# A change to a kernel

A Trainium2 kernel in raw Bass. Each change is traced through the code before it is run; then its result is given, and at the end why.

## The inputs

From the reference program:

~~~python
kernel_name = 'mk_flamingo_gated_d1_seqx_r4_c52ec3'
~~~

The reference program's inputs, by name, type and shape:

~~~text
x: float32 [32, 128, 256]
ctx_1024: float32 [32, 128, 256]
g_xattn: float32 [1]
g_ffn: float32 [1]
L0_xattn_wq_w: float32 [256, 256]
L0_xattn_wq_b: float32 [256]
L0_xattn_wk_w: float32 [256, 256]
L0_xattn_wk_b: float32 [256]
L0_xattn_wv_w: float32 [256, 256]
L0_xattn_wv_b: float32 [256]
L0_xattn_fo_w: float32 [256, 256]
L0_xattn_fo_b: float32 [256]
L0_ffn_weight: float32 [256, 256]
~~~

## The kernel

This version passes the check below. Parts that the changes do not touch are left out, as marked.

~~~python
from contextlib import ExitStack
import concourse.bass as bass
from concourse import mybir
F32 = mybir.dt.float32
F32R = mybir.dt.float32r
ALU = mybir.AluOpType
ACT = mybir.ActivationFunctionType
AX_X = mybir.AxisListType.X
P = 128
HEADS = 16
GROUP = 4
MASKED = -1e30
LN_EPS = 1e-5
TERNARY_EPS = 1e-5
LAG = dict(ln1=0, turn=1, project=5, score=13, value=14, out=20, x1t=21, ffn=22)
CHUNKS = ((0, 1), (2, 3), (4,), (5,))
FIRST = LAG["score"]
AHEAD = 2
C_AHEAD = 2
SLOTS = 26
FREE = 16
SHARED = (*range(14, 27), 28)
ROOMY = 24
TWIN = 27
SLOW = 26
def gated_block(nc, x, ctx, g_xattn, g_ffn, wq, bq, wk, bk, wv, bv, wo, bo, wf, out, q_dram, k_dram, v_dram,
                attn_dram):
    B, L, D = x.shape
    HD = D // HEADS
    KC = D // P
    NT = B
    NG = NT // GROUP
    N = GROUP * L
    SQ = 4
    R = N // 8
    HV = HD + 1
    assert L == P and D == KC * P and HD == 16 and HEADS == 16 and NT % GROUP == 0 and R == 64
    STEPS = NT + LAG["ffn"] + 1
    OPENED = FIRST - LAG["turn"]
    with ExitStack() as es:
        def sb(name, shape, dt=F32):
            return es.enter_context(nc.sbuf_tensor(name, shape, dt))
        def ps(name):
            return es.enter_context(nc.psum_tensor(name, [P, 512], F32))
        def sem(name):
            return es.enter_context(nc.semaphore(name))
        def sems(name, n):
            return [sem(f"{name}{i}") for i in range(n)]
        x_all = sb("x_all", [P, SLOTS, D])
        c_in = sb("c_in", [P, 4, D])
        xn = sb("xn", [P, 4, D])
        xc_t = sb("xc_t", [P, 2, 2, 2 * KC, N], F32R)
        x1_t = sb("x1_t", [P, 2, 2, KC * L], F32R)
        nat = sb("nat", [P, 6, N])
        q_z = sb("q_z", [P, 2, 2, HEADS, R])
        k_z = sb("k_z", [P, 2, GROUP, HEADS, R])
        v_z = sb("v_z", [P, 2, GROUP, HV, R])
        shifted = sb("shifted", [P, 2, 256])
        probs_t = sb("probs_t", [P, 2, 16, 2, HEADS])
        row_max = sb("row_max", [P, 16])
        recip = sb("recip", [P, 16])
        attn = sb("attn", [P, 256])
        attn_t = sb("attn_t", [P, 2, HEADS, R])
        attn_in = sb("attn_in", [P, 2, KC, N])
        stats1 = sb("stats1", [P, 8, 6])
        mv1 = sb("mv1", [P, 8, 2])
        var1 = sb("var1", [P, 8])
        rstd1 = sb("rstd1", [P, 8])
        mr1 = sb("mr1", [P, 8])
        base1 = sb("base1", [P, 8])
        stats2 = sb("stats2", [P, 2, 6])
        mv2 = sb("mv2", [P, 2, 2])
        var2 = sb("var2", [P, 2])
        rstd2 = sb("rstd2", [P, 2])
        gain2 = sb("gain2", [P, 8])
        neg_half = sb("neg_half", [P, 4])
        ident = sb("ident", [P, P])
        in_class = sb("in_class", [P, 8])
        is_low = sb("is_low", [P, 1])
        half_bias = sb("half_bias", [P, 2])
        wq_t = sb("wq_t", [P, 2, KC, D], F32R)
        wk_t = sb("wk_t", [P, 2, KC, D], F32R)
        wv_t = sb("wv_t", [P, 2, KC, D], F32R)
        wo_t = sb("wo_t", [P, KC * D])
        wf_t = sb("wf_t", [P, KC * D], F32R)
        wt = sb("wt", [P, KC * D])
        bo_gated = sb("bo_gated", [P, D])
        bias_col = sb("bias_col", [P, 3 * KC])
        gates = sb("gates", [P, 2])
        gates_t = sb("gates_t", [P, 2])
        scal = sb("scal", [P, 8])
        p_tr = ps("p_tr")
        p_proj = [ps("p_proj0"), ps("p_proj1")]
        p_score = ps("p_score")
        p_tx = ps("p_tx")
        p_value = ps("p_value")
        p_out = ps("p_out")
        p_ffn = ps("p_ffn")
        p_turn = p_tx[:, 0:256]
        p_abs = p_score[:, 256:257]
        w_loaded = sems("w_loaded", 5)
        bias_loaded = [sem("k_bias_loaded"), sem("v_bias_loaded"), sem("q_bias_loaded")]
        gates_loaded = sem("gates_loaded")
        x_loaded = sems("x_loaded", 8)
        c_loaded = sems("c_loaded", 4)
        y_stored = sems("y_stored", 4)
        nat_written = [sem("k_written"), sem("v_written"), sem("q_written")]
        q_stacked = sems("q_stacked", 2)
        k_stacked = sems("k_stacked", 2)
        v_stacked = sems("v_stacked", 2)
        attn_written = sem("attn_written")
        attn_loaded = sems("attn_loaded", 2)
        q_zeroed = sem("q_zeroed")
        k_zeroed = sems("k_zeroed", 2)
        v_zeroed = sems("v_zeroed", 2)
        v_ones = sems("v_ones", 2)
        const_ready = sem("const_ready")
        ones_ready = sem("ones_ready")
        q_bias_scaled = sem("q_bias_scaled")
        is_low_ready = sem("is_low_ready")
        masks_ready = sem("masks_ready")
        warmed = sem("warmed")
        wo_ordered = sem("wo_ordered")
        w_transposed = sem("w_transposed")
        w_hi = sem("w_hi")
        abs_summed = sem("abs_summed")
        abs_total = sem("abs_total")
        setup_chain = sem("setup_chain")
        w_ready = sem("w_ready")
        wf_ready = sem("wf_ready")
        gates_tanh = sem("gates_tanh")
        bo_ready = sem("bo_ready")
        stats1_done = sem("stats1_done")
        mv1_done = sem("mv1_done")
        var1_done = sem("var1_done")
        rstd1_done = sem("rstd1_done")
        mr1_done = sem("mr1_done")
        base1_done = sem("base1_done")
        stats2_done = sem("stats2_done")
        mv2_done = sem("mv2_done")
        var2_done = sem("var2_done")
        rstd2_done = sem("rstd2_done")
        gain2_done = sem("gain2_done")
        mean_ready = sem("mean_ready")
        wt_ready = sem("wt_ready")
        wt_meant = sem("wt_meant")
        xn_ready = sem("xn_ready")
# ... lines 148 to 152 left out
        projected = sem("projected")
        nat_ready = sem("nat_ready")
        scored = sem("scored")
        max_done = sem("max_done")
        shift_done = sem("shift_done")
        probs_turned = sem("probs_turned")
        exp_done = sem("exp_done")
        value_done = sem("value_done")
        recip_done = sem("recip_done")
        attn_kept = sem("attn_kept")
        attn_turned = sem("attn_turned")
        out_done = sem("out_done")
        x1_ready = sem("x1_ready")
        x1_turned = sem("x1_turned")
        x1_hi = sem("x1_hi")
        x1_lo = sem("x1_lo")
        ffn_done = sem("ffn_done")
        y_ready = sem("y_ready")
        y_scaled = sem("y_scaled")
        y_added = sem("y_added")
        weights = [wk, wv, wq, wo, wf]
        w_raw = [attn_t[:, i // 2, 8 * (i % 2):8 * (i % 2) + 8, :].rearrange("p i r -> p (i r)").rearrange(
            "p (c d) -> p c d", c=KC) for i in range(4)]
        w_raw.append(attn_in[:, 0, 0, :].rearrange("p (c d) -> p c d", c=KC))
        wo_raw = attn_in[:, 0, 1, :].rearrange("p (c d) -> p c d", c=KC)
        w_bank = [p_out, p_ffn, p_value, p_out, p_ffn]
        bo_row = attn
        y_part = xn[:, 0:2, :]
        mean_row = attn_in[:, 1, 0, 0:P]
        ones_f = shifted[:, 0, 0:P]
        q_scale = float(HD) ** -0.5
        KINDS = ((wk_t, 1.0, KC, True), (wv_t, 1.0, KC, False), (wq_t, q_scale, 0, True))
        PAIRS = (("c", 0), ("c", 2), ("c", 4), ("x", 0), ("x", 2), ("c", 6), ("x", 4), ("x", 6))
        PLACES = ((0, 0), (0, 1), (0, 2), (0, 3), (0, 4), (0, 5), (1, 0), (1, 1), (1, 2), (1, 3), (1, 4), (1, 5))
        def place(g, c):
            return PLACES.index((g, c)) if g < 2 else 6 * g + c
        def pair_bank(j):
            return (p_tr, p_score, p_tx)[j % 3]
        def tr_bank(t):
            return {8: p_tx, 10: p_value, 11: p_out}.get(t, p_tr)
        def turns(t):
            return 1 + PAIRS.index(("x", t // 2 * 2)) if t < 8 else t + 1
        def c_turns(t):
            return 1 + PAIRS.index(("c", t // 2 * 2)) if t < 8 else t + 1
        def head_minor(w):
            return w.rearrange("p (c i d) -> p c d i", c=KC, i=HEADS)
        def scratch(dram, g):
            if dram is attn_dram:
                return dram[g:g + 1, :, :].rearrange("a p m -> (a p m)")
            n = NT // 2 // NG
            return dram[n * g:n * g + n, :, :, :].rearrange("a m p r -> (a m p r)")
        def chunk_rows(dram, g, c):
            return scratch(dram, g).rearrange("(k c p r) -> c p k r", k=8, c=KC, r=R)[c, :, :, :]
        def class_rows(dram, g, first, n):
            return scratch(dram, g).rearrange("(n f) -> n f", n=P)[first:first + n, :]
        def row(g, u, sq, x, s2):
            return 16 * sq + 8 * x + 4 * s2 + u if g < NG - 1 else 16 * u + 4 * sq + 2 * x + s2
        def x1t_bank(o):
            if o < FREE:
                return p_tx[:, 256:512]
            return p_score[:, 0:256] if o >= TWIN and o % 2 == 1 else p_proj[0][:, 0:256]
        def x1_at(o, part):
            if o < ROOMY:
                return x1_t[:, o % 2, part, :]
            return xc_t[:, 0, 0, o % 4, part * KC * L:(part + 1) * KC * L]
        def ffn_bank(f):
            return (p_proj[1] if f >= FREE and f % 2 == 1 else p_ffn)[:, 0:D]
        def x1t_of(s):
            o = at(s, "x1t")
            if o is None or o == NT - 1:
                return ()
            return (NT - 2, NT - 1) if o == NT - 2 else (o,)
        def biased(s):
            return max(0, min(NT, s - 1, s - 14 if s < 20 else 6 + 2 * (s - 19)))
        def wait_y(engine, f):
            if f in SHARED:
                engine.wait_ge(y_added, SHARED.index(f) + 1)
            else:
                engine.wait_ge(y_ready, f + 1 - sum(1 for n in SHARED if n < f))
        def wait_products(engine, f):
            if f in SHARED:
                engine.wait_ge(y_scaled, SHARED.index(f) + 1)
            else:
                wait_y(engine, f)
        def at(s, stage):
            n = s - LAG[stage]
            if stage in ("x1t", "ffn") and n >= SLOW:
                n = n - 1 if n > SLOW else NT
            return n if 0 <= n < NT else None
        def begun(s, stage):
            return max(0, min(NT, s - LAG[stage] + 1))
        block = es.enter_context(nc.Block())
        @block.sync
        def _(sp):
            def load_x(t):
                if t >= 8:
                    sp.wait_ge(xn_ready, t - 7)
                if t >= SLOTS:
                    sp.wait_ge(y_stored[(t - SLOTS) % 4], 16 * ((t - SLOTS) // 4 + 1))
                sp.dma_start(x_all[:, t % SLOTS, :], x[t, :, :]).then_inc(x_loaded[t % 8], 16)
            def load_c(t):
                if t >= 4:
                    sp.wait_ge(xc_turned, c_turns(t - 4))
                sp.dma_start(c_in[:, t % 4, :], ctx[t, :, :]).then_inc(c_loaded[t % 4], 16)
            def load_weight(i):
                sp.dma_start(w_raw[i], weights[i].rearrange("(c p) d -> p c d", p=P)).then_inc(w_loaded[i], 16)
            def load_bias(i):
                for c in range(KC):
                    b = (bk, bv, bq)[i]
                    if KINDS[i][3]:
                        col = b.rearrange("(i c d a) -> c d i a", c=KC, i=HEADS, a=1)[c, :, :, :]
                    else:
                        col = b[c * P:c * P + P].rearrange("(p a) -> p a", a=1)
                    sp.dma_start(bias_col[:, KC * i + c:KC * i + c + 1], col,
                                 allow_slow_non_contiguous=True).then_inc(bias_loaded[i], 16)
            def load_gates():
                sp.dma_start(bo_row[:, :], bo.rearrange("(a d) -> a d", a=1).to_broadcast([P, D])
                             ).then_inc(gates_loaded, 16)
                for i, g in enumerate((g_xattn, g_ffn)):
                    sp.dma_start(gates[:, i:i + 1],
                                 g.rearrange("(a d) -> a d", a=1).to_broadcast([P, 1])).then_inc(gates_loaded, 16)
            def read_q(g):
                sp.wait_ge(nat_written[2], 32 * (g + 1))
                if g >= 2:
                    sp.wait_ge(scored, GROUP * (g - 1))
                else:
                    sp.wait_ge(q_zeroed, g + 1)
                for a in range(2):
                    sp.dma_start(q_z[64 * a:64 * a + 64, g % 2, a, :, :].rearrange("p i r -> p (i r)"),
                                 class_rows(q_dram, g, 64 * a, 64)).then_inc(q_stacked[g % 2], 16)
            def read_k(g):
                sp.wait_ge(nat_written[0], 32 * (g + 1))
                if g >= 2:
                    sp.wait_ge(scored, GROUP * (g - 1))
                else:
                    sp.wait_ge(k_zeroed[g], 2)
                for b in range(GROUP):
                    for a in range(2):
                        h = 64 * a + 16 * b
                        sp.dma_start(k_z[h:h + 16, g % 2, b, :, :].rearrange("p i r -> p (i r)"),
                                     class_rows(k_dram, g, h, 16)).then_inc(k_stacked[g % 2], 16)
            def read_v(g):
                sp.wait_ge(nat_written[1], 32 * (g + 1))
                if g >= 2:
                    sp.wait_ge(value_done, GROUP * (g - 1))
                else:
                    sp.wait_ge(v_zeroed[g], 2)
                for b in range(GROUP):
                    sp.dma_start(v_z[32 * b:32 * b + 32, g % 2, b, 0:HD, :].rearrange("p d r -> p (d r)"),
                                 class_rows(v_dram, g, 32 * b, 32)).then_inc(v_stacked[g % 2], 16)
            def write_attn(g):
                sp.wait_ge(attn_turned, GROUP * (g + 1))
                sp.dma_start(attn_dram[g, :, :], attn_t[:, g % 2, :, :].rearrange("p i r -> p (i r)")
                             ).then_inc(attn_written, 16)
            def read_attn(g):
                sp.wait_ge(attn_written, 16 * (g + 1))
                if g >= 2:
                    sp.wait_ge(out_done, GROUP * (g - 1))
                for c in range(KC):
                    sp.dma_start(attn_in[:, g % 2, c, :].rearrange("p (k r) -> p k r", r=R),
                                 chunk_rows(attn_dram, g, c)).then_inc(attn_loaded[g % 2], 16)
            def last_rows(u):
                return scratch(attn_dram, NG - 1).rearrange("(u f) -> u f", u=GROUP)[u, :]
            def write_last(u):
                g = NG - 1
                sp.wait_ge(attn_turned, GROUP * g + u + 1)
                sp.dma_start(last_rows(u).rearrange("(p f) -> p f", p=P),
                             attn_t[:, g % 2, 4 * u:4 * u + 4, :].rearrange("p i r -> p (i r)")
                             ).then_inc(attn_written, 16)
            def read_last(u):
                g = NG - 1
                sp.wait_ge(attn_written, 16 * (g + u + 1))
                if u == 0:
                    sp.wait_ge(out_done, GROUP * (g - 1))
                for c in range(KC):
                    sp.dma_start(attn_in[:, g % 2, c, u * P:u * P + P].rearrange("p (k r) -> p k r", k=8),
                                 last_rows(u).rearrange("(k c p r) -> c p k r", k=8, c=KC, p=P)[c, :, :, :]
                                 ).then_inc(attn_loaded[g % 2], 16)
            def store(f):
                wait_y(sp, f)
                sp.dma_start(out[f, :, :], x_all[:, f % SLOTS, :]).then_inc(y_stored[f % 4], 16)
            def step(s):
                a = s - LAG["value"]
                if a >= GROUP and a % GROUP == 0 and a // GROUP < NG:
                    read_attn(a // GROUP - 1)
                if NT - GROUP < a <= NT:
                    read_last(a - 1 - (NT - GROUP))
                if AHEAD <= s + AHEAD < NT:
                    load_x(s + AHEAD)
                if AHEAD <= s + C_AHEAD < NT:
                    load_c(s + C_AHEAD)
                f = at(s - 1, "ffn")
                if f is not None:
                    store(f)
                n = s - LAG["project"]
                if s == FIRST + 1:
                    read_k(1)
                if s == FIRST + 2:
                    read_q(1)
                if s == FIRST + 3:
                    read_v(1)
                if n >= 2 * GROUP and n % GROUP == 3 and n // GROUP < NG:
                    read_k(n // GROUP)
                if n == NT:
                    write_attn(a // GROUP)
                if n >= 3 * GROUP and n % GROUP == 0 and n // GROUP <= NG:
                    read_v(n // GROUP - 1)
                    read_q(n // GROUP - 1)
                if 0 <= a < NT - GROUP and a % GROUP == GROUP - 1 and n != NT:
                    write_attn(a // GROUP)
                elif NT - GROUP <= a < NT:
                    write_last(a - (NT - GROUP))
            load_c(1)
            load_weight(0)
            load_c(3)
            load_x(1)
            load_x(3)
            load_weight(1)
            load_weight(2)
            load_bias(0)
            for t in range(4, 8):
                load_x(t)
            load_c(4)
            load_c(5)
            load_bias(1)
            load_bias(2)
            load_c(6)
            load_c(7)
            load_weight(3)
            load_weight(4)
            load_gates()
            for t in range(8, 13):
                load_x(t)
            read_k(0)
            for t in range(8, 12):
                load_c(t)
            read_q(0)
            load_x(13)
            load_c(12)
            load_c(13)
            read_v(0)
            for t in range(14, FIRST + AHEAD):
                load_x(t)
            load_c(14)
            for s in range(FIRST, STEPS + 1):
                step(s)
            for i in range(4):
                sp.wait_ge(y_stored[i], 16 * (NT // 4))
        @block.gpsimd
        def _(pool):
            pool.memset(ident[:, :], 0.0).then_inc(const_ready, 1)
            pool.memset(neg_half[:, :], -0.5).then_inc(const_ready, 1)
            pool.memset(mean_row[:, :], 1.0 / D).then_inc(mean_ready, 1)
            pool.memset(in_class[:, :], 1.0).then_inc(const_ready, 1)
            pool.wait_ge(const_ready, 3)
            pool.affine_select(out=ident[:, :], in_=ident[:, :], compare_op=ALU.not_equal, fill=1.0, base=0,
                               pattern=[[-1, P]], channel_multiplier=1).then_inc(const_ready, 1)
            pool.affine_select(out=in_class[:, :], in_=in_class[:, :], compare_op=ALU.is_ge, fill=0.0, base=0,
                               pattern=[[-16, 8]], channel_multiplier=1).then_inc(const_ready, 1)
            pool.wait_ge(const_ready, 5)
            pool.affine_select(out=in_class[:, :], in_=in_class[:, :], compare_op=ALU.is_ge, fill=0.0, base=15,
                               pattern=[[16, 8]], channel_multiplier=-1).then_inc(const_ready, 1)
            def fill_q(slot):
                pool.memset(q_z[:, slot, :, :, :], 0.0).then_inc(q_zeroed, 1)
            def fill_k(slot, half):
                pool.memset(k_z[:, slot, 2 * half:2 * half + 2, :, :], 0.0).then_inc(k_zeroed[slot], 1)
            def fill_v(slot, half):
                pool.memset(v_z[:, slot, 2 * half:2 * half + 2, :, :], 0.0).then_inc(v_zeroed[slot], 1)
            def order_wo():
                pool.wait_ge(w_loaded[3], 16)
                nc.gpsimd.tensor_copy(wo_raw.rearrange("p c (d i) -> p c d i", i=HEADS),
                                      w_raw[3].rearrange("p c (i d) -> p c d i", i=HEADS)).then_inc(wo_ordered, 1)
            def spreads1(t, n):
                i = t % 8
                pool.wait_ge(mv1_done, t + n)
                nc.gpsimd.tensor_scalar(var1[:, i:i + n], mv1[:, i:i + n, 1], LN_EPS, None, ALU.add
                                        ).then_inc(var1_done, n)
                pool.wait_ge(var1_done, t + n)
                nc.gpsimd.tensor_tensor(rstd1[:, i:i + n], var1[:, i:i + n], neg_half[:, 0:n], ALU.pow
                                        ).then_inc(rstd1_done, n)
                pool.wait_ge(rstd1_done, t + n)
                if n == 1:
                    nc.gpsimd.tensor_scalar(base1[:, i:i + 1], mv1[:, i, 0:1], rstd1[:, i:i + 1], -1.0, ALU.mult,
                                            ALU.mult).then_inc(base1_done, 1)
                else:
                    nc.gpsimd.tensor_tensor(mr1[:, i:i + n], mv1[:, i:i + n, 0], rstd1[:, i:i + n], ALU.mult
                                            ).then_inc(mr1_done, n)
                    pool.wait_ge(mr1_done, t + n)
                    nc.gpsimd.tensor_scalar(base1[:, i:i + n], mr1[:, i:i + n], -1.0, None, ALU.mult
                                            ).then_inc(base1_done, n)
            def normal1(t):
                i = t % 8
                pool.wait_ge(x_loaded[t % 8], 16 * (t // 8 + 1))
                if t >= 4:
                    pool.wait_ge(xc_turned, turns(t - 4))
                pool.wait_ge(base1_done, t + 1)
                nc.gpsimd.tensor_scalar(xn[:, t % 4, :], x_all[:, t % SLOTS, :], rstd1[:, i:i + 1], base1[:, i:i + 1],
                                        ALU.mult, ALU.add).then_inc(xn_ready, 1)
            def gains2(o):
                i = o % 2
                pool.wait_ge(mv2_done, o + 1)
                nc.gpsimd.tensor_scalar(var2[:, i:i + 1], mv2[:, i, 1:2], LN_EPS, None, ALU.add).then_inc(var2_done, 1)
                pool.wait_ge(var2_done, o + 1)
                nc.gpsimd.tensor_tensor(rstd2[:, i:i + 1], var2[:, i:i + 1], neg_half[:, 0:1], ALU.pow
                                        ).then_inc(rstd2_done, 1)
                if o == 0:
                    pool.wait_ge(setup_chain, 4)
                if o >= 8:
                    wait_y(pool, o - 8)
                pool.wait_ge(rstd2_done, o + 1)
                nc.gpsimd.tensor_tensor(gain2[:, o % 8:o % 8 + 1], rstd2[:, i:i + 1], scal[:, 4:5], ALU.mult
                                        ).then_inc(gain2_done, 1)
            def add_y(f):
                i = SHARED.index(f)
                pool.wait_ge(y_scaled, i + 1)
                nc.gpsimd.tensor_tensor(x_all[:, f % SLOTS, :], x_all[:, f % SLOTS, :], y_part[:, i % 2, :], ALU.add
                                        ).then_inc(y_added, 1)
            def add_bias(o):
                if o == 0:
                    pool.wait_ge(bo_ready, 1)
                pool.wait_ge(xn_ready, o + 1)
                nc.gpsimd.tensor_tensor(x_all[:, o % SLOTS, :], x_all[:, o % SLOTS, :], bo_gated[:, :], ALU.add
                                        ).then_inc(bias_added, 1)
            def step(s):
# ... lines 477 to 501 left out
            spreads1(8, 4)
            for t in range(8, 12):
                normal1(t)
            spreads1(12, 1)
            normal1(12)
            fill_k(1, 0)
            fill_k(1, 1)
            for s in range(FIRST, STEPS):
                step(s)
        @block.scalar
        def _(act):
            def load_c(t):
                act.dma_start(c_in[:, t, :], ctx[t, :, :]).then_inc(c_loaded[t], 16)
            def load_x(t):
                act.dma_start(x_all[:, t, :], x[t, :, :]).then_inc(x_loaded[t], 16)
            def weight_hi(i):
                w, scale, _, minor = KINDS[i]
                act.wait_ge(w_transposed, i + 1)
                src = w_bank[i][:, :]
                to = w[:, 0, :, :].rearrange("p c d -> p (c d)")
                if minor:
                    src = head_minor(src)
                    to = to.rearrange("p (c d i) -> p c d i", c=KC, i=HEADS)
                act.activation(to, src, ACT.Copy, scale=scale).then_inc(w_hi, 1)
            def weights_of():
                act.wait_ge(w_transposed, 4)
                act.activation(wo_t[:, :], w_bank[3][:, :], ACT.Copy).then_inc(w_hi, 1)
                act.wait_ge(w_loaded[4], 16)
                act.activation(wt[:, :],
                               w_raw[4].rearrange("p c d -> p (c d)"), ACT.Abs,
                               accum_out=scal[:, 0:1]).then_inc(abs_summed, 1)
            def gates_of():
                act.wait_ge(gates_loaded, 48)
                act.activation(gates_t[:, :], gates[:, :], ACT.Tanh).then_inc(gates_tanh, 1)
                act.wait_ge(gates_tanh, 1)
                act.activation(bo_gated[:, :], bo_row[:, :], ACT.Copy, scale=gates_t[:, 0:1]).then_inc(bo_ready, 1)
            def write_chunk(g, c):
                act.wait_ge(nat_ready, place(g, c) + 1)
                act.dma_start(chunk_rows((k_dram, v_dram, q_dram)[c // KC], g, c % KC),
                              nat[:, c, :].rearrange("p (k r) -> p k r", r=R)).then_inc(nat_written[c // KC], 16)
            def keep_chunk(g, c):
                i = place(g, c)
                act.wait_ge(projected, i + 1)
                if g == 0:
                    if c // KC < 2:
                        act.wait_ge(bias_loaded[c // KC], 16 * KC)
                    else:
                        act.wait_ge(q_bias_scaled, 1)
                if g > 0:
                    act.wait_ge(nat_written[c // KC], 32 * g)
                src, to = p_proj[i % 2][:, :], nat[:, c, :]
                if g < NG - 1:
                    y = 16 if KINDS[c // KC][3] else 8
                else:
                    y = 4 if KINDS[c // KC][3] else 2
                src = src.rearrange("p (w h y) -> p h w y", h=8, y=y)
                to = to.rearrange("p (h w y) -> p h w y", h=8, y=y)
                act.activation(to, src, ACT.Identity, bias=bias_col[:, c:c + 1]).then_inc(nat_ready, 1)
                write_chunk(g, c)
            def pair_hi(j):
                what, t = PAIRS[j]
                b = 0 if what == "x" else KC
                act.wait_ge(xc_turned, j + 1)
                to = xc_t[:, t // GROUP, 0, b:b + KC, t % GROUP * L:t % GROUP * L + 2 * L]
                act.activation(to.rearrange("p k (t l) -> p k t l", t=2),
                               pair_bank(j)[:, :].rearrange("p (t k l) -> p k t l", t=2, k=KC), ACT.Copy
                               ).then_inc(xc_hi, 1)
            def tile_hi(t):
                g, o = t // GROUP, t % GROUP * L
                act.wait_ge(xc_turned, t + 1)
                if g >= 2:
                    act.wait_ge(projected, 6 * (g - 1))
                act.activation(xc_t[:, g % 2, 0, :, o:o + L], tr_bank(t)[:, :].rearrange("p (b l) -> p b l", b=2 * KC),
                               ACT.Copy).then_inc(xc_hi, 1)
            def scale_y(f):
                i = SHARED.index(f)
                act.wait_ge(ffn_done, f + 1)
                act.wait_ge(gain2_done, f + 1)
                if i >= 2:
                    act.wait_ge(y_added, i - 1)
                act.activation(y_part[:, i % 2, :], ffn_bank(f), ACT.Copy, scale=gain2[:, f % 8:f % 8 + 1]
                               ).then_inc(y_scaled, 1)
            def step(s):
# ... lines 585 to 587 left out
                for o in x1t_of(s):
                    act.wait_ge(x1_turned, o + 1)
                    if ROOMY <= o < ROOMY + 4:
                        act.wait_ge(projected, 6 * NG)
                    elif o >= ROOMY:
                        act.wait_ge(ffn_done, o - 3)
                    elif o >= 2:
                        act.wait_ge(ffn_done, o - 1)
                    act.activation(x1_at(o, 0), x1t_bank(o), ACT.Copy).then_inc(x1_hi, 1)
# ... lines 597 to 650 left out
        def _(dve):
            def fill_v(slot, half):
                dve.memset(v_z[:, slot, 2 * half:2 * half + 2, :, :], 0.0).then_inc(v_zeroed[slot], 1)
            def ones_v(slot):
                dve.wait_ge(v_zeroed[slot], 2)
                for b in range(GROUP):
                    dve.memset(v_z[32 * b:32 * b + 32, slot, b, HD, :], 1.0).then_inc(v_ones[slot], 1)
            def weight_lo(i):
                w, scale, _, minor = KINDS[i]
                dve.wait_ge(w_hi, i + 1)
                for kc in range(KC):
                    src = w_bank[i][:, kc * D:kc * D + D]
                    hi, lo = w[:, 0, kc, :], w[:, 1, kc, :]
                    if minor:
                        src = src.rearrange("p (i d) -> p d i", i=HEADS)
                        hi, lo = (v.rearrange("p (d i) -> p d i", i=HEADS) for v in (hi, lo))
                    dve.scalar_tensor_tensor(out=lo, in0=src, scalar=scale, in1=hi.bitcast(F32),
                                             op0=ALU.mult, op1=ALU.subtract).then_inc(w_ready, 1)
            def scale_q_bias():
                dve.wait_ge(bias_loaded[2], 16 * KC)
                dve.tensor_scalar(bias_col[:, 2 * KC:3 * KC], bias_col[:, 2 * KC:3 * KC], q_scale, None, ALU.mult
                                  ).then_inc(q_bias_scaled, 1)
            def masks():
                dve.wait_ge(const_ready, 6)
                dve.tensor_reduce(is_low[:, :], in_class[:, :].rearrange("p (b s) -> p s b", s=2)[:, 1:2, :], AX_X,
                                  ALU.add).then_inc(is_low_ready, 1)
                dve.wait_ge(is_low_ready, 1)
                dve.tensor_scalar(half_bias[:, 0:1], is_low[:, :], MASKED, None, ALU.mult).then_inc(masks_ready, 1)
                dve.tensor_scalar(half_bias[:, 1:2], is_low[:, :], -1.0, -MASKED, ALU.add, ALU.mult
                                  ).then_inc(masks_ready, 1)
            def mean_abs():
                dve.wait_ge(abs_total, 1)
                dve.tensor_scalar(scal[:, 1:2], p_abs, 1.0 / (D * D), TERNARY_EPS, ALU.mult, ALU.max
                                  ).then_inc(setup_chain, 1)
            def ternary(part):
                above, below = x1_t[:, 0, :, :], x1_t[:, 1, :, :]
                above, below = (v.rearrange("p x d -> p (x d)") for v in (above, below))
                if part == 0:
                    dve.wait_ge(gates_tanh, 1)
                    dve.wait_ge(setup_chain, 1)
                    dve.tensor_scalar(scal[:, 2:3], scal[:, 1:2], 0.5, None, ALU.mult).then_inc(setup_chain, 1)
                    dve.tensor_scalar(scal[:, 3:4], scal[:, 1:2], -0.5, None, ALU.mult).then_inc(setup_chain, 1)
                    dve.tensor_tensor(scal[:, 4:5], scal[:, 1:2], gates_t[:, 1:2], ALU.mult).then_inc(setup_chain, 1)
                elif part == 1:
                    dve.wait_ge(setup_chain, 4)
                    dve.wait_ge(w_transposed, 5)
                    dve.tensor_scalar(above, w_bank[4][:, :], scal[:, 2:3], None, ALU.is_gt).then_inc(setup_chain, 1)
                elif part == 2:
                    dve.tensor_scalar(below, w_bank[4][:, :], scal[:, 3:4], None, ALU.is_lt).then_inc(setup_chain, 1)
                elif part == 3:
                    dve.wait_ge(setup_chain, 6)
                    dve.tensor_tensor(wt[:, :], above.bitcast(F32), below.bitcast(F32), ALU.subtract).then_inc(wt_ready, 1)
                else:
                    dve.wait_ge(wt_meant, 1)
                    dve.tensor_tensor(wf_t[:, :].rearrange("p (c d) -> p c d", c=KC),
                                      wt[:, :].rearrange("p (c d) -> p c d", c=KC),
                                      p_ffn[:, 0:D].rearrange("p (a d) -> p a d", a=1).to_broadcast([P, KC, D]),
                                      ALU.subtract).then_inc(wf_ready, 1)
            def statistics1(t, n):
                for u in range(t, t + n):
                    dve.wait_ge(x_loaded[u % 8], 16 * (u // 8 + 1))
                    if u >= 8:
                        dve.wait_ge(mv1_done, u - 7)
                    dve.bn_stats(stats1[:, u % 8, :], x_all[:, u % SLOTS, :]).then_inc(stats1_done, 1)
                dve.wait_ge(stats1_done, t + n)
                for u in range(t, t + n):
                    if u >= 8:
                        dve.wait_ge(xn_ready, u - 7)
                    dve.bn_aggr(mv1[:, u % 8, :], stats1[:, u % 8, :]).then_inc(mv1_done, 1)
            def pair_lo(j):
                what, t = PAIRS[j]
                b = 0 if what == "x" else KC
                dve.wait_ge(xc_hi, j + 1)
                part = [xc_t[:, t // GROUP, i, b:b + KC, t % GROUP * L:t % GROUP * L + 2 * L].rearrange(
                    "p k (t l) -> p k t l", t=2) for i in range(2)]
                dve.tensor_tensor(part[1], pair_bank(j)[:, :].rearrange("p (t k l) -> p k t l", t=2, k=KC),
                                  part[0].bitcast(F32), ALU.subtract).then_inc(xc_lo, 1)
            def tile_parts(t):
                g, o = t // GROUP, t % GROUP * L
                dve.wait_ge(xc_turned, t + 1)
                dve.wait_ge(projected, place(0, 5) + 1)
                dve.tensor_copy(xc_t[:, g % 2, 0, :, o:o + L], tr_bank(t)[:, :].rearrange("p (b l) -> p b l", b=2 * KC)
                                ).then_inc(opened_hi, 1)
                dve.wait_ge(opened_hi, t - 7)
                low_part(t)
            def tile_lo(t):
                dve.wait_ge(xc_hi, len(PAIRS) + t - OPENED + 1)
                low_part(t)
            def low_part(t):
                g, o = t // GROUP, t % GROUP * L
                dve.tensor_tensor(xc_t[:, g % 2, 1, :, o:o + L], tr_bank(t)[:, :].rearrange("p (b l) -> p b l", b=2 * KC),
                                  xc_t[:, g % 2, 0, :, o:o + L].bitcast(F32), ALU.subtract).then_inc(xc_lo, 1)
            def step(s):
                f = at(s - 1, "ffn")
                if f is not None and f not in SHARED:
                    dve.wait_ge(ffn_done, f + 1)
                    dve.wait_ge(gain2_done, f + 1)
                    dve.scalar_tensor_tensor(out=x_all[:, f % SLOTS, :], in0=ffn_bank(f),
                                             scalar=gain2[:, f % 8:f % 8 + 1],
                                             in1=x_all[:, f % SLOTS, :], op0=ALU.mult, op1=ALU.add).then_inc(y_ready, 1)
                t = at(s, "ln1")
                if t is not None:
# ... lines 753 to 765 left out
                if v is not None:
# ... lines 767 to 771 left out
                    dve.tensor_tensor(attn[:, :].rearrange("p (k d) -> p k d", d=HD), out3[:, :, 0:HD],
                                      recip[:, :].rearrange("p (k a) -> p k a", a=1).to_broadcast([P, 16, HD]),
                                      ALU.mult).then_inc(attn_kept, 1)
                for o in x1t_of(s):
                    dve.wait_ge(x1_hi, o + 1)
                    dve.tensor_tensor(x1_at(o, 1), x1t_bank(o), x1_at(o, 0).bitcast(F32),
                                      ALU.subtract).then_inc(x1_lo, 1)
                if v is not None:
# ... lines 780 to 783 left out
                    if g >= 2:
                        dve.wait_ge(attn_written, 16 * (g - 1))
                    if g < NG - 1:
                        to = attn_t[:, g % 2, :, :].rearrange("p i (b l z u) -> p u z b l i", b=GROUP, l=2, z=2)
# ... lines 788 to 795 left out
                if o is not None:
                    dve.wait_ge(out_done, o + 1)
                    dve.wait_ge(bias_added, o + 1)
                    dve.scalar_tensor_tensor(out=x_all[:, o % SLOTS, :], in0=p_out[:, 0:D], scalar=gates_t[:, 0:1],
                                             in1=x_all[:, o % SLOTS, :], op0=ALU.mult, op1=ALU.add).then_inc(x1_ready, 1)
                    dve.wait_ge(x1_ready, o + 1)
                    if o >= 2:
# ... lines 803 to 839 left out
        def _(pe):
            def turn_weight(i):
                pe.wait_ge(w_loaded[i], 16)
                if i == 3:
                    pe.wait_ge(wo_ordered, 1)
                w = wo_raw if i == 3 else w_raw[i]
                for kc in range(KC):
                    for oc in range(KC):
                        o = kc * D + oc * P
                        last = pe.transpose(w_bank[i][:, o:o + P], w[:, oc, kc * P:kc * P + P], ident[:, :])
                last.then_inc(w_transposed, 1)
            def scores(e):
# ... lines 852 to 869 left out
            def turn_probs(s, e):
                pe.wait_ge(shift_done, e + 1)
                if e >= 1:
                    pe.wait_ge(exp_done, 2 * e)
                else:
                    pe.wait_ge(xc_lo, 9)
                if begun(s, "x1t") > 0:
                    pe.wait_ge(x1_lo, min(begun(s, "x1t"), FREE))
                for s2 in range(2):
                    last = pe.transpose(p_turn[:, P * s2:P * s2 + P], shifted[:, e % 2, P * s2:P * s2 + P], ident[:, :])
                last.then_inc(probs_turned, 1)
            def values(v):
# ... lines 882 to 901 left out
            PARTS = ((0, 0), (0, 1), (1, 0))
            OPENING_PARTS = ((0, 0), (1, 0), (0, 1))
            def warm(n):
                pe.wait_ge(ones_ready, 1)
                for _ in range(n):
                    pe.matmul(p_proj[1][:, 0:P], ones_f[:, :], ones_f[:, :], start=True, stop=True)
            def project(g, c):
# ... lines 909 to 911 left out
                if g >= 2:
                    if c == 0:
                        pe.wait_ge(xc_lo, GROUP * (g + 1))
                elif c % KC == 0:
                    pe.wait_ge(xc_hi, (c_turns if c < 2 * KC else turns)(GROUP * g + 3))
                if i >= 2:
# ... lines 918 to 931 left out
            def turn_pair(j):
# ... lines 933 to 937 left out
                for u in range(t, t + 2):
# ... lines 939 to 944 left out
                    for kc in range(KC):
                        o = (u - t) * KC * L + kc * L
                        last = pe.transpose(pair_bank(j)[:, o:o + L], src[:, kc * P:kc * P + P], ident[:, :])
                last.then_inc(xc_turned, 1)
            def turn_tile(t):
                pe.wait_ge(xn_ready, t + 1)
                pe.wait_ge(c_loaded[t % 4], 16 * (t // 4 + 1))
                if t == 10:
                    pe.wait_ge(w_ready, 3 * KC)
                elif t == 11:
                    pe.wait_ge(w_hi, 4)
                else:
                    pe.wait_ge(xc_lo, {8: 6, 9: 7, OPENED: 10}.get(t, t))
                for i in range(2 * KC):
                    src = xn[:, t % 4, i * P:i * P + P] if i < KC else c_in[:, t % 4, (i - KC) * P:(i - KC) * P + P]
                    last = pe.transpose(tr_bank(t)[:, i * L:(i + 1) * L], src, ident[:, :])
                last.then_inc(xc_turned, 1)
            def mean_weights():
                pe.wait_ge(mean_ready, 1)
                pe.wait_ge(wt_ready, 1)
                for kc in range(KC):
                    last = pe.matmul(p_ffn[:, 0:D], mean_row[:, :], wt[:, kc * D:(kc + 1) * D], start=(kc == 0),
                                     stop=(kc == KC - 1))
                last.then_inc(wt_meant, 1)
            def sum_abs():
                pe.wait_ge(abs_summed, 1)
                pe.wait_ge(ones_ready, 1)
                pe.wait_ge(xc_lo, len(PAIRS))
                pe.matmul(p_abs, ones_f[:, :], scal[:, 0:1], start=True, stop=True).then_inc(abs_total, 1)
            def step(s):
# ... lines 975 to 977 left out
                v = at(s, "value")
                if v is not None:
                    values(v)
                for o in x1t_of(s):
                    pe.wait_ge(x1_ready, o + 1)
                    if o > TWIN:
                        pe.wait_ge(x1_lo, o - 1)
                    elif o == TWIN:
                        pe.wait_ge(shift_done, NT)
                    elif o >= 1:
                        pe.wait_ge(x1_lo, o)
                    if o < FREE:
                        pe.wait_ge(exp_done, 2 * begun(s - 1, "score"))
                    elif o == FREE:
                        pe.wait_ge(nat_ready, 6 * NG - 1)
                    for kc in range(KC):
                        last = pe.transpose(x1t_bank(o)[:, kc * L:(kc + 1) * L], x_all[:, o % SLOTS, kc * P:kc * P + P], ident[:, :])
                    last.then_inc(x1_turned, 1)
                t = at(s, "turn")
                if t is not None:
                    turn_tile(t)
                late = at(s, "x1t") is not None and at(s, "x1t") >= FREE
                if late and e is not None:
                    turn_probs(s, e)
                o = at(s, "out")
                if o is not None:
                    g, q = o // GROUP, o % GROUP
                    if g == NG - 1:
                        pe.wait_ge(attn_loaded[g % 2], 16 * KC * (g // 2 + q + 1))
                    elif q == 0:
                        pe.wait_ge(attn_loaded[g % 2], 16 * KC * (g // 2 + 1))
                    if o >= 1:
                        pe.wait_ge(x1_ready, o)
                    else:
                        pe.wait_ge(wf_ready, 1)
                    for kc in range(KC):
                        last = pe.matmul(p_out[:, 0:D], attn_in[:, g % 2, kc, q * P:q * P + P],
                                         wo_t[:, kc * D:(kc + 1) * D], start=(kc == 0), stop=(kc == KC - 1))
                    last.then_inc(out_done, 1)
                n = at(s, "project")
                chunks = () if n is None else CHUNKS[n % GROUP]
                for c in chunks[:1]:
                    project(n // GROUP, c)
                if not late and e is not None:
                    turn_probs(s, e)
                for c in chunks[1:]:
                    project(n // GROUP, c)
                f = at(s, "ffn")
                if f is not None:
                    pe.wait_ge(x1_lo, f + 1)
                    if f == FREE + 1:
                        pe.wait_ge(nat_ready, 6 * NG)
                    elif f > FREE:
                        wait_products(pe, f - 2)
                    elif f >= 1:
                        wait_products(pe, f - 1)
                    for kc in range(KC):
# ... lines 1035 to 1078 left out
_INS = ["x", "ctx_1024", "g_xattn", "g_ffn", "L0_xattn_wq_w", "L0_xattn_wq_b", "L0_xattn_wk_w", "L0_xattn_wk_b",
        "L0_xattn_wv_w", "L0_xattn_wv_b", "L0_xattn_fo_w", "L0_xattn_fo_b", "L0_ffn_weight"]
def kernel(**inputs):
# ... lines 1082 to 1086 left out
    for name in _INS:
        a = _np.ascontiguousarray(inputs[name])
        arrays[f"in_{name}"] = a
        args.append(nc.dram_tensor(f"in_{name}", a.shape, mybir.dt.from_np(a.dtype), kind="ExternalInput").ap())
    args.append(nc.dram_tensor("out_x", inputs["x"].shape, F32, kind="ExternalOutput").ap())
    batches, tokens, dim = inputs["x"].shape
    for name, shape in (("q", (batches // 2, 4 * dim // P, P, tokens // 2)),
# ... lines 1094 to 1096 left out
        args.append(nc.dram_tensor(f"scratch_{name}", shape, F32, kind="Internal").ap())
# ... lines 1098 to 1101 left out
~~~

## The check

Each version is built for the chip and then run in the instruction-level simulator with its race detector on. The run must end, and the outputs must be finite and agree with the reference within bounds. A version can fail by a data race, a semaphore race, a deadlock, NaN or inf, wrong values, a read of memory that it has not written, or a refusal by the build. The simulator fills memory that was never written with NaN and refuses most reads of bytes that still belong to an earlier tile.

## Change 1, to the kernel above

~~~diff
--- before.py
+++ after.py
@@ -83,7 +83,7 @@
         wv_t = sb("wv_t", [P, 2, KC, D], F32R)
         wo_t = sb("wo_t", [P, KC * D])
         wf_t = sb("wf_t", [P, KC * D], F32R)
-        wt = sb("wt", [P, KC * D])
+        wt = sb("wt", [P, KC * D], F32R)
         bo_gated = sb("bo_gated", [P, D])
         bias_col = sb("bias_col", [P, 3 * KC])
         gates = sb("gates", [P, 2])
@@ -109,6 +109,8 @@
         k_stacked = sems("k_stacked", 2)
         v_stacked = sems("v_stacked", 2)
         attn_written = sem("attn_written")
+        last_written = sems("last_written", GROUP)
+        last_loaded = sems("last_loaded", GROUP)
         attn_loaded = sems("attn_loaded", 2)
         q_zeroed = sem("q_zeroed")
         k_zeroed = sems("k_zeroed", 2)
@@ -178,7 +180,8 @@
         w_bank = [p_out, p_ffn, p_value, p_out, p_ffn]
         bo_row = attn
         y_part = xn[:, 0:2, :]
-        mean_row = attn_in[:, 1, 0, 0:P]
+        mean_row = x1_t[:, 0, 0, 0:P]
+        wf_abs = attn_in[:, 1, 1, :]
         ones_f = shifted[:, 0, 0:P]
         q_scale = float(HD) ** -0.5
         KINDS = ((wk_t, 1.0, KC, True), (wv_t, 1.0, KC, False), (wq_t, q_scale, 0, True))
@@ -318,16 +321,16 @@
                 sp.wait_ge(attn_turned, GROUP * g + u + 1)
                 sp.dma_start(last_rows(u).rearrange("(p f) -> p f", p=P),
                              attn_t[:, g % 2, 4 * u:4 * u + 4, :].rearrange("p i r -> p (i r)")
-                             ).then_inc(attn_written, 16)
+                             ).then_inc(last_written[u], 16)
             def read_last(u):
                 g = NG - 1
-                sp.wait_ge(attn_written, 16 * (g + u + 1))
+                sp.wait_ge(last_written[u], 16)
                 if u == 0:
                     sp.wait_ge(out_done, GROUP * (g - 1))
                 for c in range(KC):
                     sp.dma_start(attn_in[:, g % 2, c, u * P:u * P + P].rearrange("p (k r) -> p k r", k=8),
                                  last_rows(u).rearrange("(k c p r) -> c p k r", k=8, c=KC, p=P)[c, :, :, :]
-                                 ).then_inc(attn_loaded[g % 2], 16)
+                                 ).then_inc(last_loaded[u], 16)
             def store(f):
                 wait_y(sp, f)
                 sp.dma_start(out[f, :, :], x_all[:, f % SLOTS, :]).then_inc(y_stored[f % 4], 16)
@@ -335,8 +338,12 @@
                 a = s - LAG["value"]
                 if a >= GROUP and a % GROUP == 0 and a // GROUP < NG:
                     read_attn(a // GROUP - 1)
+                if a == NT - 1:
+                    write_last(GROUP - 1)
                 if NT - GROUP < a <= NT:
                     read_last(a - 1 - (NT - GROUP))
+                if NT - GROUP < a < NT - 1:
+                    write_last(a - (NT - GROUP))
                 if AHEAD <= s + AHEAD < NT:
                     load_x(s + AHEAD)
                 if AHEAD <= s + C_AHEAD < NT:
@@ -360,8 +367,8 @@
                     read_q(n // GROUP - 1)
                 if 0 <= a < NT - GROUP and a % GROUP == GROUP - 1 and n != NT:
                     write_attn(a // GROUP)
-                elif NT - GROUP <= a < NT:
-                    write_last(a - (NT - GROUP))
+                elif a == NT - GROUP:
+                    write_last(0)
             load_c(1)
             load_weight(0)
             load_c(3)
@@ -383,9 +390,9 @@
             load_gates()
             for t in range(8, 13):
                 load_x(t)
-            read_k(0)
             for t in range(8, 12):
                 load_c(t)
+            read_k(0)
             read_q(0)
             load_x(13)
             load_c(12)
@@ -402,7 +409,6 @@
         def _(pool):
             pool.memset(ident[:, :], 0.0).then_inc(const_ready, 1)
             pool.memset(neg_half[:, :], -0.5).then_inc(const_ready, 1)
-            pool.memset(mean_row[:, :], 1.0 / D).then_inc(mean_ready, 1)
             pool.memset(in_class[:, :], 1.0).then_inc(const_ready, 1)
             pool.wait_ge(const_ready, 3)
             pool.affine_select(out=ident[:, :], in_=ident[:, :], compare_op=ALU.not_equal, fill=1.0, base=0,
@@ -527,7 +533,7 @@
                 act.wait_ge(w_transposed, 4)
                 act.activation(wo_t[:, :], w_bank[3][:, :], ACT.Copy).then_inc(w_hi, 1)
                 act.wait_ge(w_loaded[4], 16)
-                act.activation(wt[:, :],
+                act.activation(wf_abs,
                                w_raw[4].rearrange("p c d -> p (c d)"), ACT.Abs,
                                accum_out=scal[:, 0:1]).then_inc(abs_summed, 1)
             def gates_of():
@@ -700,10 +706,12 @@
                 elif part == 3:
                     dve.wait_ge(setup_chain, 6)
                     dve.tensor_tensor(wt[:, :], above.bitcast(F32), below.bitcast(F32), ALU.subtract).then_inc(wt_ready, 1)
+                    dve.wait_ge(wt_ready, 1)
+                    dve.tensor_scalar(mean_row, ident[:, :], 0.0, 1.0 / D, ALU.mult, ALU.add).then_inc(mean_ready, 1)
                 else:
                     dve.wait_ge(wt_meant, 1)
                     dve.tensor_tensor(wf_t[:, :].rearrange("p (c d) -> p c d", c=KC),
-                                      wt[:, :].rearrange("p (c d) -> p c d", c=KC),
+                                      wt[:, :].bitcast(F32).rearrange("p (c d) -> p c d", c=KC),
                                       p_ffn[:, 0:D].rearrange("p (a d) -> p a d", a=1).to_broadcast([P, KC, D]),
                                       ALU.subtract).then_inc(wf_ready, 1)
             def statistics1(t, n):
@@ -1003,7 +1011,7 @@
                 if o is not None:
                     g, q = o // GROUP, o % GROUP
                     if g == NG - 1:
-                        pe.wait_ge(attn_loaded[g % 2], 16 * KC * (g // 2 + q + 1))
+                        pe.wait_ge(last_loaded[q], 16 * KC)
                     elif q == 0:
                         pe.wait_ge(attn_loaded[g % 2], 16 * KC * (g // 2 + 1))
                     if o >= 1:
~~~

### Trace

1. Hunks in order.
 - `wt` changes dtype to F32R.
 - Semaphores `last_written` and `last_loaded` are added, four each.
 - `mean_row` moves from `attn_in[:, 1, 0]` to `x1_t[:, 0, 0, 0:P]`, and `wf_abs = attn_in[:, 1, 1, :]` is new.
 - `write_last` and `read_last` use the per-`u` semaphores.
 - SP `step` moves the `write_last` calls.
 - `read_k(0)` moves behind `load_c(8..11)`.
 - The Pool memset of `mean_row` goes.
 - The ACT Abs pass writes `wf_abs` instead of `wt`.
 - DVE part 3 waits on `wt_ready` and writes `mean_row`; part 4 bitcasts `wt`.
 - PE waits on `last_loaded[q]` for the last group.

2. Shapes. HD == 16 and HEADS == 16 give D = 256, so KC = 2; N = 512. `wt` is [P, 512] at 4 bytes before and after, so space does not grow. `wf_abs` is [P, 512], and its input flattens to KC*D = 512, so they match. `x1_t[:, 0, 0, 0:P]` is [P, 128] out of KC*L = 256. Listing the named semaphores gives well under 200, eight new ones included, against the 256 on the core, of which some are reserved.

3. Do the operand types of `pe.matmul(p_ffn[:, 0:D], mean_row[:, :], wt[...])` still pair? Both were F32 and both are now F32R. `wt` is written by `dve.tensor_tensor(wt[:, :], ...)` with an F32R output, and `mean_row` by `dve.tensor_scalar(mean_row, ident[:, :], 0.0, 1.0 / D, ...)`, also an F32R output. Neither was filled under an F32 name. The values are -1, 0, 1 and 1/256, exact in a reduced mantissa, so the mean stays right. Part 4 reads `wt[:, :].bitcast(F32)` next to F32 PSUM data and writes F32R `wf_t`, as before.

4. `mean_row` lies in the first 128 columns of `above`. Can the new write hit data still being read? `above` is read only by the subtract, which increments `wt_ready`. The DVE then runs `dve.wait_ge(wt_ready, 1)` before writing. This wait supplies the completion. That hazard is closed by the added line.

5. Is `ident` finished when the DVE reads it? Part 1 has waited for `w_transposed` at 5, and those increments come from PE transposes that read `ident`. The PE's own wait on `const_ready` is in omitted lines; the printed `masks()` also waits for `const_ready` at 6, which covers the affine_select on `ident`, though its call site is omitted. Multiplying 0/1 entries by 0.0 and adding 1/256 yields a finite 1/256.

6. Who overwrites `mean_row` after the PE reads it? ACT writes `x1_at(0, 0)`, which is `x1_t[:, 0, 0, :]`, after `x1_turned` 1. That needs `x1_ready` 1, which needs `out_done` 1. PE `out` for o = 0 waits for `wf_ready` 1; DVE part 4 signals it after `wt_meant` 1, the last mean matmul. The chain orders read before write.

7. Does PE deadlock on `mean_ready`? `mean_weights` waits for `mean_ready` and `wt_ready`; both now come from part 3, and part 3 waits only for `setup_chain` 6, plus its own `wt_ready`. PE already needed `wt_ready` at that place, so the new increment asks for nothing later in PE's stream. The bank read by parts 1 and 2, `p_ffn`, has been read before the matmul overwrites it, because `wt_ready` follows `setup_chain` 6. Pool's `const_ready` counts are unaffected: the three remaining memsets are `ident`, `neg_half` and `in_class`, and `wait_ge(const_ready, 3)` still matches.

8. `wf_abs`. `w_raw[4]` is `attn_in[:, 0, 0]` and `wo_raw` is `attn_in[:, 0, 1]`; neither overlaps slot 1. Nothing reads `wf_abs`; the sum goes through `accum_out=scal[:, 0:1]`. The next writer is `read_attn(1)` at a = 8. It waits for `attn_written` 32, hence `attn_turned` 8, which follows the attention work. The Abs pass precedes `abs_summed`, PE `sum_abs`, `abs_total`, then `mean_abs` on the DVE in the setup. The setup also gates `wf_ready` before output tile 0. The write is ordered long before that DMA. `wt` also loses its former first writer, so one WAW pair disappears.

9. SP schedule for the last group, with NT = 32 taken from the shape of `x` and NG = 8:
 - a = 28: `read_attn(6)`, then `write_last(0)` at the end.
 - a = 29: `read_last(0)`, `write_last(1)`.
 - a = 30: `read_last(1)`, `write_last(2)`.
 - a = 31: `write_last(3)`, `read_last(2)`.
 - a = 32: `read_last(3)`.

 Each u is written once and read once, write first. `n == NT` falls at a = 23, `write_attn(5)`, unaffected.

10. Can `write_last(3)`, now ahead of `read_last(2)` and the store at s = 45, block itself? It waits for `attn_turned` 32, from tile v = 31 at s = 45. PE at s = 45 runs `values(31)`, x1t 24, out 25 and ffn 23. Out 25 needs `attn_loaded[0]` from `read_attn(6)`, issued at s = 42. `read_last(2)` feeds out 30 at s = 50. The store held back is f = 22, and `y_stored` is waited on only by `load_x` for t ≥ 26, issued by s = 29, and at the end. Even if the softmax path lags, no cycle forms.

11. Counts. `last_written[u]` receives one 16 and is waited at 16. `last_loaded[u]` receives KC = 2 DMAs of 16, waited at 32. `attn_loaded[1]` now takes groups 1, 3, 5 only; the top wait is 16·2·3 = 96, matching. `attn_written` ends at 16·7 = 112; the printed waits are `read_attn(6)` at 112 and the DVE at 16·(7−1) = 96 for g = 7. The `read_last(0)` wait on `out_done` 24 protects slot 1 from group 5. Later u follow it on SP, so the same wait covers them. Own semaphores for in-flight DMAs agree with the DMA page's advice of one semaphore per slot.

12. `read_k(0)` behind `load_c(8..11)`: those wait for `xc_turned` 3, 3, 6, 6. Pair 5 needs c tiles 6 and 7, loaded earlier by SP. Could a turn before it need K stacked? `k_stacked` would be consumed by `scores`, whose body is omitted, and scoring starts at step 13. The printed projection waits name `xc_hi` and `xc_lo` products, neither fed by `read_k`. Its own conditions, `nat_written[0]` 32 and `k_zeroed[0]` 2, come from other engines. `load_c(12)` still comes after it. No cycle.

13. Omitted lines in `step`, `scores`, `values` and `turn_pair` are not guessed at. The riskiest new access is the `mean_row` write over live `above`, closed by `dve.wait_ge(wt_ready, 1)` and, on the far side, by `pe.wait_ge(wf_ready, 1)`. No printed line leaves a fault, so the forecast is that the version passes.

Verdict before the run: it passes the check (chance of passing: 90 in 100).

### Result

The version passed the check. It also gave the right result on a Trainium2 chip.

## Why change 1 passed

A near version failed with a semaphore race:

~~~text
SemaphoreRace: SP (I-444) waits for semaphore $134 attn_written >= 160, which can be met by SP (I-438) (incremented it to 160) and also by SP (I-442) (incremented it to 176): on hardware the wait may pass after either.
~~~

From that version to this one:

~~~diff
--- before.py
+++ after.py
@@ -110,4 +110,6 @@
         v_stacked = sems("v_stacked", 2)
         attn_written = sem("attn_written")
+        last_written = sems("last_written", GROUP)
+        last_loaded = sems("last_loaded", GROUP)
         attn_loaded = sems("attn_loaded", 2)
         q_zeroed = sem("q_zeroed")
@@ -320,8 +322,8 @@
                 sp.dma_start(last_rows(u).rearrange("(p f) -> p f", p=P),
                              attn_t[:, g % 2, 4 * u:4 * u + 4, :].rearrange("p i r -> p (i r)")
-                             ).then_inc(attn_written, 16)
+                             ).then_inc(last_written[u], 16)
             def read_last(u):
                 g = NG - 1
-                sp.wait_ge(attn_written, 16 * (g + u + 1))
+                sp.wait_ge(last_written[u], 16)
                 if u == 0:
                     sp.wait_ge(out_done, GROUP * (g - 1))
@@ -329,5 +331,5 @@
                     sp.dma_start(attn_in[:, g % 2, c, u * P:u * P + P].rearrange("p (k r) -> p k r", k=8),
                                  last_rows(u).rearrange("(k c p r) -> c p k r", k=8, c=KC, p=P)[c, :, :, :]
-                                 ).then_inc(attn_loaded[g % 2], 16)
+                                 ).then_inc(last_loaded[u], 16)
             def store(f):
                 wait_y(sp, f)
@@ -1010,5 +1012,5 @@
                     g, q = o // GROUP, o % GROUP
                     if g == NG - 1:
-                        pe.wait_ge(attn_loaded[g % 2], 16 * KC * (g // 2 + q + 1))
+                        pe.wait_ge(last_loaded[q], 16 * KC)
                     elif q == 0:
                         pe.wait_ge(attn_loaded[g % 2], 16 * KC * (g // 2 + 1))
~~~

The riskiest place is SP's last group. Change 1 puts `write_last(GROUP - 1)` ahead of `read_last` at `a == NT - 1`. With NT = 32 and NG = 8, SP issues write 3 before read 2, and nothing makes it wait for write 2 to land.

In the near version both writes increment `attn_written`, and `read_last(2)` waits for 16·(7+2+1) = 160. Write 2 brings the count to 160 and write 3 to 176. These are the message's values, so I-438 is likely write 2, I-442 write 3 and I-444 the wait of read 2.

The rule is the message's: a wait must not be open to either of two unordered increments. The Trainium skill's DMA page gives the ground: a DMA's 16 increments come from engines that finish independently, so a later DMA can fill an earlier one's count. Read 2 could then likely fetch unwritten rows on a chip (not run).

This version closes it: `.then_inc(last_written[u], 16)` and `sp.wait_ge(last_written[u], 16)` leave one DMA per semaphore.

The kernel before change 1 shared `attn_written` safely. There `write_last` ended each step, so read 2's wait was passed before write 3 was issued.

The trace in hindsight. The forecast was right. Steps 9 and 11 decided it: step 9 lists write 3 ahead of `read_last(2)` at a = 31, and step 11 counts one 16 and one wait of 16 on each `last_written[u]`. Step 11 tied this only loosely to the reordering, and never said that a shared count of 160 would be ambiguous. Step 13 named the `mean_row` write as riskiest instead.

Step 9 took NT = 32 from the shape of `x`; the message's 160 and 176 agree with NG = 8. Steps 5, 10 and 12 leaned on left-out lines for the `masks()` call site, the path to `attn_turned` and the use of K. The pass settles those doubts for this check, and the chip run gave the right result.

To carry over. When a DMA issue is moved ahead of a wait on an earlier DMA, check whether both increment the semaphore being waited on; if they do, and the moved DMA is not ordered after the earlier one's completion, the count no longer shows which transfer landed.
